# A change to a kernel

A Trainium2 kernel in raw Bass. Each change is traced through the code before it is run; then its result is given, and at the end why.

## The inputs

The reference program's inputs, by name, type and shape:

~~~text
x: float32 [4, 1024, 256]
ctx_768: float32 [4, 77, 192]
mask_BxS2_bk0: bool [4, 77]
L0_xattn_ln_x_g: float32 [192]
L0_xattn_ln_x_b: float32 [192]
L0_xattn_ln_l_g: float32 [256]
L0_xattn_ln_l_b: float32 [256]
L0_xattn_qn_g: float32 [64]
L0_xattn_kn_g: float32 [64]
L0_xattn_Wq: float32 [256, 256]
L0_xattn_Wkv: float32 [512, 192]
L0_xattn_Wlkv: float32 [512, 256]
L0_xattn_Wo: float32 [256, 256]
L0_xattn_bo: float32 [256]
L0_ffn_gate_w: float32 [64, 256]
L0_ffn_gate_bias: float32 [64]
L0_ffn_w_gate: float32 [64, 256, 128]
L0_ffn_w_up: float32 [64, 256, 128]
L0_ffn_w_down: float32 [64, 128, 256]
~~~

## The kernel

This version passes the check below. Parts that the changes do not touch are left out, as marked.

~~~python
from contextlib import ExitStack
import numpy as np
import concourse.bass as bass
from concourse import mybir
F32 = mybir.dt.float32
F32R = mybir.dt.float32r
BF16 = mybir.dt.bfloat16
U32 = mybir.dt.uint32
I32 = mybir.dt.int32
U8 = mybir.dt.uint8
ALU = mybir.AluOpType
ACT = mybir.ActivationFunctionType
AX = mybir.AxisListType
P = 128
B, S, D = 4, 1024, 256
NCTX, DCTX = 77, 192
H, DH = 4, 64
PR = H // 2
TPB = S // P
QT = 4
QW = QT * P
NKT = TPB + 1
NCP = NCTX + 1
NK = S + NCP
VW = DH + 1
VP = 3 * DH
NSC = 3
E, TOPK, G, TG, CAP = 64, 8, 8, 4, 256
# ... lines 29 to 38 left out
SIDE = 3
RING = 8
PLANES = 3
# ... lines 42 to 56 stand in the diff
        "qb": {"pe": 0.9, "act": 1.2}, "residual": {"pool": 3.2}, "proj": {"pe": 0.9, "dve": 1.1}, "store": {},
        "hn_scale": {"dve": 0.7}, "hn": {"act": 0.6}, "hn_turn": {"pe": 0.25, "act": 0.4},
        "logits": {"pe": 0.45, "act": 0.25}, "gates": {"dve": 0.9}, "group_sums": {"dve": 2.2}, "groups": {"dve": 0.9},
# ... lines 60 to 80 left out
ROOM = 1
# ... lines 82 to 85 left out
class Plan:
    def __init__(self):
        self.tasks, self.steps, self.blocks = [], [], []
        self.slots, self.load, self.at, self.newest, self.last_scatter = {}, {}, {}, {}, 0
# ... lines 90 to 112 left out
        for x, q, at in LAST_ROUTES:
# ... lines 114 to 153 left out
    def put(self, t, first, after=(), room=ROOM):
        first = max([first, self.newest.get(t[0], first)] + [self.at[k] + hop for k, hop in after])
        cost = COST[t[0]]
        def over(g):
            return max([0.0] + [self.load.get((e, g), 0.0) + c - SLOT for e, c in cost.items()])
        g = min(range(first, first + room + 1), key=over)
        self.slots.setdefault(g, []).append(t)
        for e, c in cost.items():
            self.load[(e, g)] = self.load.get((e, g), 0.0) + c
        self.at[t] = self.newest[t[0]] = g
        return g
    def chain(self, tasks, first, after=(), pace=0):
# ... lines 166 to 174 left out
    def keys(self, b, first, free, pace):
        begin = max(first, self.at[("stats", b, STATS_PIECES - 1)] + 1 if b else first)
        for pair in range(KEY_PAIRS):
            tiles = key_order(b)[2 * pair:2 * pair + 2]
            for j in tiles:
                n = key_order(b).index(j)
# ... lines 181 to 187 stand in the diff
            turned = [(("k_turn", b, key_order(b)[2 * pair - 1]), 1), (("ql", b, pair - 1), 1)] if pair else []
            self.put(("hi", b, pair), first, after + turned)
            self.put(("lo", b, pair), first, [(("hi", b, pair), 1)])
            if pair < KEY_PAIRS - 1:
                late = free if tiles[0] < QT else first
                self.put(("ql", b, pair), late, [(("lo", b, pair), 0)])
# ... lines 194 to 199 left out
    def maxima(self, blk, first, due):
# ... lines 201 to 207 left out
        after = [(("neg", *self.last_blk), 1)] if first > 0 else []
        for n, t in enumerate(tasks):
            made = [(("k_turn", b, QT * t[5] + QT - 1) if t[0] == "max" else ("mask_ctx", b), 1),
# ... lines 211 to 225 left out
        first = max(first, self.last_scatter)
# ... lines 227 to 230 left out
    def add(self, kind, *args):
# ... lines 232 to 257 left out
    def needs(self, t):
        kind = t[0]
        def made(b, j, each=NKT, of=1):
# ... lines 261 to 267 stand in the diff
            mine = key_order(b).index(j) // 2
        if kind == "z":
            yield "act", 0.6, [("stats", b, STATS_PIECES - 1, "dve")] + (
# ... lines 271 to 286 stand in the diff
        elif kind == "rs":
            b, pair, piece = t[1:]
            at = KEY_PAIRS * b + pair
            if piece == 0:
                done = [("v", b, j, "dve") for j in key_order(b)[2 * pair:2 * pair + 2]]
# ... lines 292 to 336 left out
        elif kind in ("max", "max_ctx"):
            b, x = t[1:3]
            made = [("k_turn", b, QT * t[5] + j, "act") for j in range(QT)] if kind == "max" else [("mask_ctx", b, "dve")]
# ... lines 340 to 386 left out
        elif kind in CHOICE:
# ... lines 388 to 456 left out
    def normed(self, at):
        b, pair = at // KEY_PAIRS, at % KEY_PAIRS
        return ("norm_q" if pair < KEY_PAIRS - 1 else "norm", b, pair, "pool")
    def schedule(self):
# ... lines 461 to 470 left out
        for n, t in enumerate(tasks):
            parts = list(self.needs(t))
# ... lines 473 to 484 left out
        filled = 0
        self.units = []
# ... lines 487 to 528 left out
def build(nc, a, out):
    with ExitStack() as ctx:
        def sem(name):
            return ctx.enter_context(nc.semaphore(name))
# ... lines 533 to 539 stand in the diff
                 "slots_made", "rows_made", "scattered0", "scattered1",
                 *[f"w_early{n}" for n in range(3)], *[f"w_loaded{n}" for n in range(W_BUFS)],
                 *[f"x_in{n}" for n in range(RING)], "rows_turned", "turned_copied", "gate_up", "silu_made", "h_made",
# ... lines 543 to 545 left out
def rsqrt(v, link, x, shifted, y, t, pieces=range(4)):
# ... lines 547 to 554 left out
def layernorm_stats(v, link, s, m, b, piece):
# ... lines 556 to 558 left out
    if piece < 3:
# ... lines 560 to 562 left out
        for j in range(3 * piece, 3 * piece + 3):
            src = m["xin"][:, j, :] if j < TPB else m["xctx"][:]
            rj = P if j < TPB else NCTX
            i = v.bn_stats(m["bn"][0:rj, j, :], src)
        link(i)
    elif piece == 3:
        for j in range(NKT):
            rj = P if j < TPB else NCTX
# ... lines 571 to 584 left out
    else:
        rsqrt(v, link, eps_v[:, lat], shifted[:, lat], scale2[:, lat], half[:, lat], (3,))
        link(v.tensor_tensor(scale[:, lat], scale[:, lat], scale2[:, lat], ALU.mult))
        v.scalar_tensor_tensor(m["ln_nb"][:], mean, -1.0, scale[:], ALU.mult, ALU.mult).then_inc(s["stats_done"], 1)
def program(nc, a, out, slot_rows, sums, s, ctx):
    def sb(name, shape, dt=F32):
        return ctx.enter_context(nc.sbuf_tensor(name, shape, dt))
    with ExitStack() as first:
        def sb_first(name, shape, dt=F32):
            return first.enter_context(nc.sbuf_tensor(name, shape, dt))
        pool_mem = sb_first("pool", [P, PR * NKT * VP + TPB * D + 4 * 2 * D])
        K = [sb_first("K0", [P, H, NK], F32R), sb_first("K1", [P, H, NK], F32R)]
        Q0, Q1 = sb_first("Q0", [P, H, QW], F32R), [sb_first("Q1a", [P, H, QW], F32R), sb_first("Q1b", [P, H, QW], F32R)]
        QL0 = sb_first("QL0", [P, H, QT, VW], F32R)
        QL1 = [sb_first(n, [P, H, QT, VW], F32R) for n in ("QL1a", "QL1b")]
        V1 = sb_first("V1", [P, PR, NKT, VP])
        probs = sb_first("probs", [P, NPR, 2, QW])
        oT = sb_first("oT", [P, PR, QW])
        xres = sb_first("xres", [P, QT, D])
        sq = sb_first("sq", [P, 2, 2 * H, DH])
# ... lines 605 to 617 stand in the diff
    gate_bias = sb("gate_bias_s", [P, E])
# ... lines 619 to 626 stand in the diff
    slot_base = sb("slot_base", [P, E])
    token_id = sb("token_id", [P, TPB])
# ... lines 629 to 647 stand in the diff
    mp = sb("mp", [P, 2, QT, 3])
    mx = sb("mx", [P, 2, QT])
    bnC, mvC = sb("bnC", [P, QT, 6]), sb("mvC", [P, QT, 2])
# ... lines 651 to 661 stand in the diff
    selb = sb("selb", [P, QT, E], BF16)
    carry = sb("carry", [P, QT + 1, E], BF16)
    wden = sb("wden", [P, QT])
    slot_idx = [sb("slot_idx0", [P, QT, 8], U32), sb("slot_idx1", [P, QT, 8], U32)]
    ps_s = ctx.enter_context(nc.psum_tensor("ps_s", [P, NSC, QW], F32))
    ps_o = ctx.enter_context(nc.psum_tensor("ps_o", [P, 2, QW], F32))
    ps_u = ctx.enter_context(nc.psum_tensor("ps_u", [P, SIDE, 512], F32))
    m = locals()
    def parts(t, count, size):
# ... lines 671 to 678 stand in the diff
    y_out = [k.rearrange("p (t d) -> p t d", t=2) for k in parts(V1_2, 6, 2 * D) + parts(oT_2, 2, 2 * D)]
    xT = [k.rearrange("p (c q) -> p c q", c=2) for k in parts(QL1b_2, 2, 2 * CAP)]
    silu, hid = parts(xres_2, 4, CAP)[0:2], parts(xres_2, 4, CAP)[2:4]
    size = NTOK // P // JOIN_PARTS * D
    sum_at = [parts(K1_2, 2, size) + parts(Q0_2, 1, size) + parts(Q1a_2, 1, size),
              parts(pool_2, 3, size) + parts(Kb_2, 1, size), parts(K0_2, 2, size) + parts(Kb_2, 2, size)[1:]
# ... lines 685 to 689 left out
    units, steps, blocks = plan.units, plan.steps, plan.blocks
# ... lines 691 to 708 left out
    def bank(u):
        return ps_u[:, unit_no[u] % SIDE, :]
    def wait_full(eng, u):
        eng.wait_ge(s["unit_full"], unit_no[u] + 1)
    def wait_empty(eng, u):
        eng.wait_ge(s["emptied_" + owner(u)], emptied[unit_no[u]])
# ... lines 715 to 718 left out
    def queries(b, x):
        return (Q0, QL0) if x == 0 else (Q1[b % 2], QL1[b % 2])
    quarters = st[:].rearrange("p c a (g e) d -> p (c a g) (e d)", e=2).rearrange("p k (f d) -> p k f d", f=4)
    def of_block(b, x, n, k):
        return (k // 2, 2 * n + k % 2) if (b, x) in BY_QUERIES else (n, k)
    def raw_pairs(at):
# ... lines 725 to 730 stand in the diff
        return (KEY_PAIRS - 1) * (at // KEY_PAIRS) + min(at % KEY_PAIRS + 1, KEY_PAIRS - 1)
    def keys_of(pair):
        return slice(2 * PR, of_tiles(pair).stop)
    def norms(r, at, pair):
        flat = r[:, at % 2].rearrange("p c a h -> p (c a h)")
        return flat if pair < KEY_PAIRS - 1 else flat[:, 2 * H:3 * H]
# ... lines 737 to 739 left out
    with ExitStack() as inner, nc.Block() as block:
        inner.enter_context(nc.allow_non_contiguous_dma(reason="small constants"))
        @block.sync
        def _(sp):
            def fill_slots(half):
                mine = slice(half * E // 2, (half + 1) * E // 2)
                sp.dma_start(slot_rows.rearrange("(e p t) r -> p e (t r)", p=P, t=2)[:, mine, :],
                             empty.rearrange("p t r -> p (t r)").unsqueeze(1).to_broadcast([P, E // 2, 2 * ROW])
                             ).then_inc(s["filled"], 16)
            def copy_kb(b, pr):
                for h in range(2 * pr, 2 * pr + 2):
                    high = slice(0, DH) if h % 2 == 0 else slice(DH, 2 * DH)
                    sp.dma_start(Kb[0:DH, h, 0:NK].bitcast(F32), K[b % 2][high, h, :].bitcast(F32)
# ... lines 753 to 761 stand in the diff
            sp.dma_start(kept[:, :, 0:NCTX], a["mask_row"].rearrange("b o n -> o b n").to_broadcast([P, B, NCTX])
                         ).then_inc(s["mask_loaded"], 16)
            sp.dma_start(bo[:], a["bo"].to_broadcast([P, D])).then_inc(s["misc_in"], 16)
            sp.dma_start(gate_bias[:], a["gate_bias"].to_broadcast([P, E])).then_inc(s["misc_in"], 16)
            sp.dma_start(wo[:], a["wo"]).then_inc(s["misc_in"], 16)
            sp.dma_start(gate[:], a["gate"]).then_inc(s["misc_in"], 16)
            sp.wait_ge(s["empty_made"], 1)
            fill_slots(0)
            for t in plan.order["sp"]:
                kind = t[0]
                if kind == "kv_done":
                    b = t[1]
                    wait_empty(sp, ("k_turn", b, NKT - 1))
                    sp.wait_ge(s["ctx_masked"], b + 1)
# ... lines 776 to 778 left out
                    if b == 0:
                        copy_kb(0, 1)
                        fill_slots(1)
                        sp.dma_start(out[NTOK:NTOK + DUMP, :].rearrange("(p t) d -> p t d", t=2),
                                     rows[1][:, 0:2, 0:D]).then_inc(s["filled"], 16)
                        for plane in sums:
                            sp.dma_start(plane.rearrange("(p t) d -> p t d", p=P),
                                         rows[1][:, 0:1, 0:D].to_broadcast([P, (NTOK + DUMP) // P, D])
                                         ).then_inc(s["filled"], 16)
                elif kind == "o_copy" and t[2:] == (1, 1):
# ... lines 789 to 792 left out
                    if b == B - 2:
                        sp.wait_ge(s["z_made"], NKT * B)
                        sp.wait_ge(s["lo_made"], KEY_PAIRS * B)
                        sp.wait_ge(s["ql_made"], (KEY_PAIRS - 1) * B)
                        for e in range(W_FREE[0]):
                            sp.dma_start(w_at[e], a["wexp"][e]).then_inc(s["w_early0"], 16)
                elif kind == "o_copy" and t[1:] == (B - 1, 0, PR - 1):
                    wait_block(sp, t[1:])
                    sp.wait_ge(s["squares_summed"], NKT * B)
                    for e in range(W_FREE[0], W_FREE[1]):
                        sp.dma_start(w_at[e], a["wexp"][e]).then_inc(s["w_early1"], 16)
                elif kind == "store":
                    b, x = t[1:]
                    wait_empty(sp, ("proj", b, x, QT - 1))
                    sp.dma_start(out_dram[b][:, QT * x:QT * x + QT, :], xres[:]).then_inc(s["x2_stored"], 16)
                elif kind == "residual":
                    b, x = t[1:]
                    before = 2 * b + x
                    if before:
                        sp.wait_ge(s["x2_stored"], 16 * before)
                        sp.wait_ge(s["hn_made"], QT * before)
                    sp.dma_start(xres[:], x_dram[b][:, QT * x:QT * x + QT, :]).then_inc(s["xres_loaded"], 16)
                elif kind == "x_next":
                    b = t[1]
                    sp.wait_ge(s["z_made"], NKT * b)
# ... lines 818 to 820 left out
            for e in range(W_FREE[1], W_FREE[2]):
                sp.dma_start(w_at[e], a["wexp"][e]).then_inc(s["w_early2"], 16)
# ... lines 823 to 829 left out
            for e in range(RING, E):
# ... lines 831 to 833 left out
                if later < E:
                    sp.dma_start(w_at[later % W_BUFS], a["wexp"][later]).then_inc(s[f"w_loaded{later % W_BUFS}"], 16)
            plane_v = [k[0:NTOK, :].rearrange("(n p t) d -> n p (t d)", p=P, t=NTOK // P // JOIN_PARTS)
                       for k in (out, *sums)]
            for plane in (*range(1, PLANES), 0):
                sp.wait_ge(s[f"added{plane}"], 32 * len(range(plane, E, PLANES)))
# ... lines 840 to 847 left out
        def _(pool):
            n_pool = 0
            def link(ins):
                nonlocal n_pool
                n_pool += 1
                ins.then_inc(s["pool_step"], 1)
                pool.wait_ge(s["pool_step"], n_pool)
            link(pool.memset(ident[:], 0.0))
            pool.affine_select(out=ident[:], in_=ident[:], compare_op=ALU.not_equal, fill=1.0, base=0,
                               pattern=[[-1, P]], channel_multiplier=1).then_inc(s["const_made"], 1)
            pool.memset(rows[1][:], 0.0)
            link(pool.memset(empty, 0.0))
            pool.iota(empty[:, :, D:D + 1], pattern=[[P, 2], [0, 1]], base=NTOK, channel_multiplier=1,
                      allow_small_or_imprecise_dtypes=True).then_inc(s["empty_made"], 1)
            pool.wait_ge(s["empty_made"], 1)
            link(pool.memset(Kb[DH:VW, :, :].bitcast(F32), 1.0))
            link(pool.memset(K[1][:, :, NK - 1:NK].bitcast(F32), 0.0))
            pool.memset(K[0][:, :, NK - 1:NK].bitcast(F32), 0.0).then_inc(s["pads_made"], 1)
            for v_ in V:
                pool.memset(v_[:, :, :, DH:2 * DH], 1.0).then_inc(s["pads_made"], 1)
            link(pool.memset(ones[:], 1.0))
            pool.affine_select(out=tri[:], in_=ones[:], compare_op=ALU.is_gt, fill=0.0, base=0, pattern=[[1, P]],
                               channel_multiplier=-1)
            pool.iota(slot_base[:], pattern=[[CAP, E]], base=1, channel_multiplier=0,
# ... lines 872 to 877 stand in the diff
                    pool.wait_ge(s["slots_made"], n + 1)
                    pool.wait_ge(s["rows_made"], n + 1)
                    pool.wait_ge(s["hn_made"], QT * (2 * b + x) + q + 1)
                    pool.wait_ge(s["filled"], 16 * FILLS)
# ... lines 882 to 887 left out
            for t in plan.order["pool"]:
                kind = t[0]
                if kind == "norm":
# ... lines 891 to 893 left out
                    if pair == KEY_PAIRS - 1:
                        rows_ = rows_[:, 2 * H:3 * H, :]
                    y = norms(rs_y, at, pair)
                    pool.wait_ge(s["rs_made"], at + 1)
                    i = pool.tensor_tensor(rows_, rows_, y.unsqueeze(2).to_broadcast([P, y.shape[1], DH]), ALU.mult)
                    if pair == KEY_PAIRS - 1:
# ... lines 900 to 913 stand in the diff
                    mine = keys_of(pair)
                    pool.wait_ge(s["hi_made"], at + 1)
                    pool.tensor_tensor(quarters[:, mine, 1:3, :], raw_pairs(at)[:, mine],
                                       quarters[:, mine, 0:4:3, :].bitcast(F32), ALU.subtract
                                       ).then_inc(s["lo_made"], 1)
                elif kind == "ql":
# ... lines 920 to 926 left out
                    for i in range(2):
                        mine = slice(PR * i, PR * (i + 1))
# ... lines 929 to 942 left out
            for e in range(E):
# ... lines 944 to 946 left out
                for t in range(2):
                    pool.indirect_dma_start(
# ... lines 949 to 951 left out
                        compute_op=ALU.add).then_inc(s[f"added{e % PLANES}"], 16)
        @block.tensor
        def _(pe):
            def free_bank(u):
                if unit_no[u] >= SIDE:
                    wait_empty(pe, units[unit_no[u] - SIDE])
            pe.wait_ge(s["const_made"], 1)
            for t in plan.order["pe"]:
# ... lines 960 to 962 left out
                if kind == "ln_turn":
                    b, j = t[1:]
                    w, rj = (P, rows_of(j)) if j < TPB else (DCTX // 2, NCTX)
                    at = made(b, j)
                    pe.wait_ge(s["z_made"], at + 1)
                    for c in range(2):
                        i = pe.transpose(bank(t)[0:w, c * P:c * P + rj], z[0:rj, at % 2, c * w:(c + 1) * w],
                                         ident[0:rj, 0:rj])
                    i.then_inc(s["unit_full"], 1)
                elif kind in ("qk", "v"):
# ... lines 973 to 992 stand in the diff
                    rj = rows_of(j)
                    at = made(b, j, KEY_PAIRS, 2)
                    pe.wait_ge(s["hi_made"], at + 1)
                    if kind == "k_turn":
# ... lines 997 to 1001 left out
                    i.then_inc(s["unit_full"], 1)
                elif kind == "max":
                    b, x, n, k, half = t[1:]
                    pr, tile = of_block(b, x, n, k)
                    if k == 0:
                        wait_empty(pe, ("k_turn", b, QT * half + QT - 1))
                        wait_empty(pe, ("q_turn", b, QT * x + QT - 1))
                    for i in range(2):
                        free_bank((*t, i))
                        pe.matmul(bank((*t, i))[:, :], queries(b, x)[0][:, 2 * pr + i, tile * P:(tile + 1) * P],
                                  K[b % 2][:, 2 * pr + i, half * 512:(half + 1) * 512], start=True, stop=True
                                  ).then_inc(s["unit_full"], 1)
                elif kind == "max_ctx":
                    b, x, n = t[1:]
                    pe.wait_ge(s["ctx_masked"], b + 1)
                    wait_empty(pe, ("q_turn", b, QT * x + QT - 1))
                    for i in range(2):
                        free_bank((*t, i))
                    for k in range(QT):
                        pr, tile = of_block(b, x, n, k)
                        for i in range(2):
# ... lines 1023 to 1027 left out
                            if k == QT - 1:
                                ins.then_inc(s["unit_full"], 1)
                elif kind == "qb":
# ... lines 1031 to 1033 left out
                    for hh in range(2):
# ... lines 1035 to 1039 left out
                        i.then_inc(s["unit_full"], 1)
                elif kind == "scores":
# ... lines 1042 to 1044 left out
                    if kt == 0:
                        wait_empty(pe, ("qb", b, x, pr, 1))
                        if x == 0:
                            pe.wait_ge(s[f"kb_copied{pr}"], 32 * (b + 1))
                            if b == 0:
                                pe.wait_ge(s["pads_made"], 2)
                    for hh in range(2):
                        h, u = 2 * pr + hh, 2 * n + hh
                        dst = ps_s[0:rk, u % NSC, :]
                        if u >= NSC:
                            pe.wait_ge(s["probs_made"], u - NSC + 1)
                        if (b, x) in BY_QUERIES:
                            for e in range(2):
                                h, mine = 2 * hh + e, slice(2 * P * e, 2 * P * (e + 1))
# ... lines 1059 to 1070 left out
                elif kind == "values":
# ... lines 1072 to 1079 left out
                    for hh in range(2):
                        pe.wait_ge(s["probs_made"], 2 * n + hh + 1)
                        if (b, x) in BY_QUERIES:
                            for e in range(2):
                                mine = slice(2 * P * e, 2 * P * (e + 1))
# ... lines 1085 to 1110 left out
                elif kind == "logits":
# ... lines 1112 to 1116 left out
                    i.then_inc(s["unit_full"], 1)
                elif kind == "pos":
                    n = pos_units.index(t)
                    if n == 0:
                        pe.wait_ge(s["const_made"], 2)
                    pe.wait_ge(s["sel_made"], n + 1)
                    first, end = t[3:]
                    for tile in range(first, end):
                        dst = bank(t)[:, tile * E:(tile + 1) * E]
# ... lines 1126 to 1129 left out
                    i.then_inc(s["unit_full"], 1)
# ... lines 1131 to 1165 left out
            for e in range(1, E):
                if e < E - 1:
                    turn(e + 1)
                gate_up(e)
                down(e - 1)
# ... lines 1171 to 1176 stand in the diff
                    wait_full(act, t)
                if kind == "z":
                    b, j = t[1:]
                    at = made(b, j)
# ... lines 1181 to 1186 stand in the diff
                    act.activation(z[0:rj, at % 2, 0:w], src, ACT.Identity, scale=ln_s[0:rj, j:j + 1],
                                   bias=ln_nb[0:rj, j:j + 1]).then_inc(s["z_made"], 1)
                elif kind == "ln_turn":
                    b, j = t[1:]
                    at = made(b, j)
                    rj = rows_of(j)
                    w = P if j < TPB else DCTX // 2
# ... lines 1194 to 1203 stand in the diff
                    b, j = t[1:]
                    rj = rows_of(j)
                    at, pair = made(b, j), made(b, j, KEY_PAIRS, 2)
                    c0 = 0 if j < TPB else 1
# ... lines 1208 to 1212 left out
                    src = bank(t)[0:rj, c0 * D:2 * D]
                    act.activation(raw[0:rj, pair % 2, c0:2, key_order(b).index(j) % 2].rearrange("p c h d -> p c (h d)"),
                                   src.rearrange("p (c d) -> p c d", d=D), ACT.Copy)
                    act.activation(sq[0:rj, at % 2, H * c0:2 * H, :], src, ACT.Square).then_inc(s["emptied_act"], 1)
                elif kind == "v":
                    b, j = t[1:]
                    rj = rows_of(j)
# ... lines 1220 to 1222 left out
                    act.activation(v_pairs[0:rj, :, j, 0:3:2, :], bank(t)[0:rj, 0:D].rearrange(
                        "p (g k d) -> p g k d", g=PR, k=2), ACT.Copy).then_inc(s["emptied_act"], 1)
                elif kind == "hi":
                    b, pair = t[1:]
                    at = KEY_PAIRS * b + pair
                    act.wait_ge(s["normed"], at + 1)
                    if at:
                        wait_full(act, ("k_turn", b, key_order(b)[2 * pair - 1]) if pair else ("k_turn", b - 1, TPB))
                        c, before = (b, pair - 1) if pair else (b - 1, KEY_PAIRS - 2)
                        wait_full(act, ("q_turn", c, key_order(c)[2 * before + 1]))
# ... lines 1233 to 1235 left out
                    mine = of_tiles(pair)
                    act.activation(quarters[:, mine, 0:4:3, :], raw_pairs(at)[:, mine], ACT.Copy
                                   ).then_inc(s["hi_made"], 1)
                elif kind == "q_turn":
                    b, j = t[1:]
                    dst, _ = queries(b, j // QT)
# ... lines 1242 to 1246 left out
                elif kind == "k_turn":
                    b, j = t[1:]
                    rj = rows_of(j)
# ... lines 1250 to 1252 left out
                elif kind == "qb":
# ... lines 1254 to 1257 left out
                    for hh in range(2):
                        wait_full(act, (*t, hh))
                        act.activation(qbT[n % 2][:, hh, :], bank((*t, hh))[0:VW, :], ACT.Copy
                                       ).then_inc(s["emptied_act"], 1)
                elif kind == "scores":
                    b, x, pr, kt = t[1:]
# ... lines 1264 to 1269 stand in the diff
                    for hh in range(2):
                        u = 2 * n + hh
                        act.wait_ge(s["scores_full"], u + 1)
                        if kt < TPB:
                            act.activation(probs[:, n % NPR, hh, :], ps_s[:, u % NSC, :], ACT.Exp
# ... lines 1275 to 1278 left out
                elif kind == "o_copy":
# ... lines 1280 to 1286 left out
                    for hh in range(2):
                        mine, other = slice(DH * hh, DH * (hh + 1)), slice(DH * (1 - hh), DH * (2 - hh))
# ... lines 1289 to 1295 left out
                elif kind == "hn":
# ... lines 1297 to 1299 left out
                    if tile == 0:
                        if b == 0:
                            act.wait_ge(s["filled"], 16 * FILLS)
# ... lines 1303 to 1306 left out
                elif kind == "hn_turn":
# ... lines 1308 to 1310 left out
                    act.activation(hnT[:, n % 2, :, :], bank(t)[:, 0:2 * P].rearrange("p (c q) -> p c q", c=2),
                                   ACT.Copy).then_inc(s["emptied_act"], 1)
# ... lines 1313 to 1318 left out
            def copy(e):
# ... lines 1320 to 1322 left out
                act.activation(xT[e % 2], ps_x[:, e % 2, :, :], ACT.Copy).then_inc(s["turned_copied"], 1)
# ... lines 1324 to 1336 left out
        def _(v):
            n_vec = 0
            def link(ins):
                nonlocal n_vec
                n_vec += 1
                ins.then_inc(s["vec_step"], 1)
                v.wait_ge(s["vec_step"], n_vec)
            v.memset(carry[:], 0.0)
            v.memset(g4[:], 3e38)
            v.memset(mv[:], 1.0)
# ... lines 1347 to 1356 stand in the diff
            v.tensor_scalar(masked[:], kept[:], 0.0, None, ALU.is_equal).then_inc(s["mask_made"], 1)
            n_part = 0
            for t in plan.order["dve"]:
# ... lines 1360 to 1370 left out
                elif kind == "v":
                    b, j = t[1:]
                    at, pair = made(b, j), made(b, j, KEY_PAIRS, 2)
                    wait_empty(v, ("qk", b, j))
# ... lines 1375 to 1378 left out
                elif kind == "rs":
# ... lines 1380 to 1382 left out
                    if piece == 0:
                        v.wait_ge(s["squares_summed"], NKT * b + min(2 * pair + 2, NKT))
                        if at >= 2:
                            v.wait_ge(s["normed"], at - 1)
# ... lines 1387 to 1396 left out
                elif kind == "mask_ctx":
                    b = t[1]
                    wait_empty(v, ("k_turn", b, TPB))
                    wait_empty(v, ("k_turn", b, 0))
                    if b == 0:
                        v.wait_ge(s["pads_made"], 2)
# ... lines 1403 to 1413 stand in the diff
                        v.tensor_reduce(mp[:, i, :, 2:3], bank((*t, i))[:, 0:QT * NCP].rearrange("p (q k) -> p q k", q=QT),
                                        AX.X, ALU.max).then_inc(s["emptied_vec"], 1)
# ... lines 1416 to 1427 left out
                elif kind == "scale":
                    b, x, pr, half = t[1:]
                    mine = slice(2 * P * half, 2 * P * (half + 1))
# ... lines 1431 to 1438 left out
                    v.tensor_tensor(out_, out_, sums_, ALU.mult).then_inc(s["o_scaled"], 1)
# ... lines 1440 to 1447 left out
                elif kind == "hn_scale":
                    b, x, piece, q0, q1 = t[1:]
                    mine = slice(q0, q1)
# ... lines 1451 to 1609 left out
~~~

## The check

Each version is built for the chip and then run in the instruction-level simulator with its race detector on. The run must end, and the outputs must be finite and agree with the reference within bounds. A version can fail by a data race, a semaphore race, a deadlock, NaN or inf, wrong values, a read of memory that it has not written, or a refusal by the build. The simulator fills memory that was never written with NaN and refuses most reads of bytes that still belong to an earlier tile.

## Change 1, to the kernel above

~~~diff
--- before.py
+++ after.py
@@ -42,15 +42,15 @@
 JOIN_PARTS = 4
 W_FREE = (16, 22, 39)
 W_BUFS = W_FREE[-1]
-NPR = 3
+NPR = 2
 KEY_PAIRS = (NKT + 1) // 2
 NORMED = {(B - 1, 0): ((0, 2), (2, 4)), (B - 1, 1): ((0, 2), (2, 3), (3, 4))}
 CHOSEN = {(B - 1, 0): ((0, 2), (2, 4))}
 BY_QUERIES = ((B - 1, 1),)
 def key_order(b):
     return (0, 1, 2, 3, 4, 5, 6, 7, TPB) if b == 0 else (4, 5, 6, 7, 0, 1, 2, 3, TPB)
-COST = {"z": {"act": 0.6}, "ln_turn": {"pe": 0.25, "act": 0.95}, "qk": {"pe": 1.75, "act": 1.2},
-        "v": {"pe": 0.9, "act": 0.4, "dve": 0.7}, "rs": {"dve": 0.7}, "norm": {"pool": 1.8}, "norm_q": {"pool": 1.5},
+COST = {"z": {"act": 0.6}, "ln_turn": {"pe": 0.25, "act": 0.95}, "qk": {"pe": 1.3, "act": 1.2}, "split": {"pool": 1.3},
+        "v": {"pe": 0.66, "act": 0.4, "dve": 0.7}, "rs": {"dve": 0.7}, "norm": {"pool": 1.8}, "norm_q": {"pool": 1.5},
         "hi": {"act": 1.7}, "lo": {"pool": 1.3}, "ql": {"pool": 1.8}, "q_turn": {"pe": 0.45, "act": 0.6},
         "k_turn": {"pe": 0.45, "act": 0.6}, "kv_done": {}, "stats": {"dve": 0.9}, "x_next": {},
         "max": {"pe": 0.45, "dve": 1.4}, "max_ctx": {"pe": 0.95, "dve": 1.0}, "mask_ctx": {"dve": 1.3}, "neg": {"dve": 0.4},
@@ -181,7 +181,9 @@
                 self.put(("z", b, j), begin + int(pace * n), [(("v", b, key_order(b)[n - 2]), 1)] if n >= 2 else [])
                 self.put(("ln_turn", b, j), first, [(("z", b, j), 1)])
                 read = [(("lo", b, pair - 2), 1), (("ql", b, pair - 2), 1)] if pair >= 2 else []
-                self.put(("qk", b, j), first, [(("ln_turn", b, j), 1)] + read)
+                if j < TPB:
+                    self.put(("split", b, j), first, [(("ln_turn", b, j), 1)])
+                self.put(("qk", b, j), first, [(("split" if j < TPB else "ln_turn", b, j), 1)] + read)
                 self.put(("v", b, j), first, [(("qk", b, j), 1)])
             after = self.chain([("rs", b, pair, n) for n in range(4)], first, [(("v", b, tiles[-1]), 1)])
             after = self.chain([("norm", b, pair)] + ([("norm_q", b, pair)] if pair < KEY_PAIRS - 1 else []), first, after)
@@ -261,7 +263,7 @@
             return each * b + key_order(b).index(j) // of
         def tile_at(at):
             return at // NKT, key_order(at // NKT)[at % NKT]
-        if kind in ("z", "ln_turn", "qk", "v", "q_turn", "k_turn"):
+        if kind in ("z", "ln_turn", "split", "qk", "v", "q_turn", "k_turn"):
             b, j = t[1:]
             at, pair = made(b, j), made(b, j, KEY_PAIRS, 2)
             two_before = tile_at(at - 2) if at >= 2 else None
@@ -271,16 +273,20 @@
                 [("ln_turn", *two_before, "pe")] if two_before else [])
         elif kind == "ln_turn":
             yield "pe", 0.25, [("z", b, j, "act")]
-            yield "act", 0.85, [(*t, "pe")] + ([("v", *two_before, "pe")] if two_before else [])
+            before = tile_at(at - 1) if at else None
+            read = [("split", *before, "pool") if before[1] < TPB else ("v", *before, "pe")] if at else []
+            yield "act", 0.85, [(*t, "pe")] + read
+        elif kind == "split":
+            yield "pool", 1.3, [("ln_turn", b, j, "act")] + ([("v", *two_before, "pe")] if two_before else [])
         elif kind == "qk":
-            yield "pe", 1.75 if j < TPB else 0.9, [("ln_turn", b, j, "act")]
+            yield "pe", 1.3 if j < TPB else 0.9, [("split", b, j, "pool") if j < TPB else ("ln_turn", b, j, "act")]
             free = []
             if pair >= 2:
                 c, k = (pair - 2) // KEY_PAIRS, (pair - 2) % KEY_PAIRS
                 free = [("lo", c, k, "pool"), ("ql", c, min(k, KEY_PAIRS - 2), "pool")]
             yield "act", 1.25 if j < TPB else 0.8, [(*t, "pe")] + free + ([("v", *two_before, "dve")] if two_before else [])
         elif kind == "v":
-            yield "pe", 0.9, [("qk", b, j, "pe")]
+            yield "pe", 0.66 if j < TPB else 0.9, [("qk", b, j, "pe")]
             yield "act", 0.4, [(*t, "pe")] + ([("values", b - 2, 1, PR - 1, NKT - 1, "pe")] if b >= 2 else [])
             yield "dve", 0.67, [("qk", b, j, "act")] + (
                 [("rs", (pair - 2) // KEY_PAIRS, (pair - 2) % KEY_PAIRS, 3, "dve")] if pair >= 2 else [])
@@ -533,7 +539,7 @@
         slot_rows = nc.dram_tensor("slot_rows", [E * CAP, ROW], F32).ap()
         sums = [nc.dram_tensor(f"sum{n}", [NTOK + DUMP, D], F32).ap() for n in range(1, PLANES)]
         names = ["x_loaded", "ctx_loaded", "wqkv_in", "wkvx_in", "qk_g_in", "misc_in", "mask_loaded", "mask_made", "ctx_masked",
-                 "const_made", "empty_made", "pads_made", "filled", "vec_step", "pool_step", "stats_done", "z_made", "unit_full",
+                 "const_made", "empty_made", "pads_made", "filled", "vec_step", "pool_step", "stats_done", "z_made", "split_made", "w_split", "unit_full",
                  "emptied_act", "emptied_vec", "squares_summed", "rs_made", "normed", "hi_made", "lo_made", "ql_made",
                  "kb_copied0", "kb_copied1", "neg_made", "scores_full", "probs_made", "values_done",
                  "o_copied", "o_scaled", "xres_loaded", "xres_based", "x2_stored", "hn_scaled", "hn_made", "sel_made",
@@ -605,13 +611,13 @@
         st = sb_first("st", [P, 2, 2, H, 2 * DH], F32R)
         Kb = sb_first("Kb", [VW, H, NK], F32R)
         qbT = [sb_first("qbT0", [VW, 2, QW], F32R), sb_first("qbT1", [VW, 2, QW], F32R)]
-        wqkv = sb_first("wqkv_s", [P, 2, 3 * D])
+        wqkv = [sb_first(n, [P, 2, 3 * D], F32R) for n in ("wqkv_hi", "wqkv_lo")]
         wkvx = sb_first("wkvx_s", [DCTX // 2, 2, 2 * D])
         rows = [sb_first("rows0", [P, QT, ROW]), sb_first("rows1", [P, QT, ROW])]
-        reused = (pool_mem, *K, Q0, *Q1, QL0, *QL1, V1, probs, oT, xres, sq, st, Kb, *qbT, wqkv, wkvx, *rows)
+        reused = (pool_mem, *K, Q0, *Q1, QL0, *QL1, V1, probs, oT, xres, sq, st, Kb, *qbT, *wqkv, wkvx, *rows)
         sizes = [int(np.prod(k.shape[1:])) for k in reused]
     (pool_2, K0_2, K1_2, Q0_2, Q1a_2, Q1b_2, QL0_2, QL1a_2, QL1b_2, V1_2, probs_2, oT_2, xres_2, sq_2, st_2,
-     Kb_2, qbT0_2, qbT1_2, wqkv_2, wkvx_2, rows0_2, rows1_2) = (
+     Kb_2, qbT0_2, qbT1_2, wqkv_2, wqkv_lo_2, wkvx_2, rows0_2, rows1_2) = (
         sb(f"again{n}", [P, size]) for n, size in enumerate(sizes))
     wo = sb("wo_s", [P, PR, D])
     gate = sb("gate_s", [P, 2, E])
@@ -619,8 +625,7 @@
     bo = sb("bo_s", [P, D])
     ln_g, ln_b = sb("ln_g_s", [P, 2]), sb("ln_b_s", [P, 2])
     lx_g, lx_b = sb("lx_g_s", [DCTX // 2, 2]), sb("lx_b_s", [DCTX // 2, 2])
-    qk_g = sb("qk_g_s", [P, 2 * DH])
-    gam = sb("gam", [P, H, DH])
+    gam = sb("gam", [P, DH])
     ident = sb("ident", [P, P])
     tri = sb("tri", [P, P], BF16)
     ones = sb("ones_b", [P, P], BF16)
@@ -629,19 +634,23 @@
     x_at, raw_at = PR * NKT * VP, PR * NKT * VP + TPB * D
     V = [pool_mem[:, 0:x_at].rearrange("p (g t d) -> p g t d", g=PR, t=NKT), V1[:]]
     den = sb("den", [P, QW])
+    staged = probs[:].rearrange("p n h q -> p (n h q)")
+    wqkv_raw = staged[:, 0:2 * 3 * D].rearrange("p (c d) -> p c d", c=2)
+    qk_g = staged[:, 2 * 3 * D:2 * 3 * D + 2 * DH]
     xin = pool_mem[:, x_at:raw_at].rearrange("p (t d) -> p t d", t=TPB)
     xctx = sb("xctx", [NCTX, DCTX])
     mask_u8 = sb("mask_u8", [NCTX, B], U8)
     mask_bias = sb("mask_bias", [NCTX, B])
     kept, masked = sb("kept", [P, B, NCP], U8), sb("masked", [P, B, NCP], U8)
-    ctx_first = sb("ctx_first", [P, H, NCP])
     bn = sb("bn", [P, NKT, 6])
     mv = sb("mv", [P, NKT, 2])
     st_v, st_t, st_r = (sb(n, [P, NKT]) for n in ("st_v", "st_t", "st_r"))
     st_i = sb("st_i", [P, NKT], U32)
     ln_s, ln_nb = sb("ln_s", [P, NKT]), sb("ln_nb", [P, NKT])
     z = sb("z", [P, 2, D])
-    lnT = sb("lnT", [P, 2, 2, P])
+    ctx_first = z[:].rearrange("p n d -> p (n d)")[:, 0:H * NCP].rearrange("p (h k) -> p h k", h=H)
+    lnT = sb("lnT", [P, 2, P])
+    lnS = sb("lnS", [P, 2, 2, 2, P], F32R)
     raw = pool_mem[:, raw_at:].rearrange("p (s c a h d) -> p s c a h d", s=2, c=2, a=2, h=H)
     rs_v, rs_y, rs_t = (sb(n, [P, 2, 2, 2, H]) for n in ("rs_v", "rs_y", "rs_t"))
     rs_i = sb("rs_i", [P, 2, 2, 2, H], U32)
@@ -651,11 +660,11 @@
     c_v, c_y, c_t, c_nb = (sb(n, [P, QT]) for n in ("c_v", "c_y", "c_t", "c_nb"))
     c_i = sb("c_i", [P, QT], U32)
     hnT = sb("hnT", [P, 2, 2, P])
-    sc, sfc, rep, sel, wsel = (sb(n, [P, QT, E]) for n in ("sc", "sfc", "rep", "sel", "wsel"))
+    sc, sfc, rep, wsel = (sb(n, [P, QT, E]) for n in ("sc", "sfc", "rep", "wsel"))
     th, key = sb("th", [P, QT, E]), wsel
     hi4, lo4 = (rep[:, :, k:k + 32].rearrange("p q (g e) -> p q g e", g=G) for k in (0, 32))
     hi2, lo2, mid2 = (key[:, :, k:k + 16].rearrange("p q (g e) -> p q g e", g=G) for k in (0, 16, 32))
-    hi1, lo1, mid1 = (sel[:, :, k:k + 8].rearrange("p q (g e) -> p q g e", g=G) for k in (0, 8, 16))
+    hi1, lo1, mid1 = (rep[:, :, k:k + 8].rearrange("p q (g e) -> p q g e", g=G) for k in (0, 8, 16))
     gs, pen = (sb(n, [P, QT, G]) for n in ("gs", "pen"))
     gm8, v8, k8, adj = (sb(n, [P, QT, 8]) for n in ("gm8", "v8", "k8", "adj"))
     g4, gr = sb("g4", [P, QT, 8]), sb("gr", [P, QT, 8])
@@ -671,8 +680,8 @@
         return [t[:, size * n:size * (n + 1)] for n in range(count)]
     w_at = parts(pool_2, 8, 3 * D) + parts(K0_2, 5, 3 * D) + parts(Q1a_2, 2, 3 * D) + parts(QL1a_2, 1, 3 * D)
     w_at += parts(Q0_2, 2, 3 * D) + parts(QL0_2, 1, 3 * D) + parts(sq_2, 1, 3 * D) + parts(st_2, 2, 3 * D)
-    w_at += parts(K1_2, 5, 3 * D) + parts(Kb_2, 5, 3 * D) + parts(probs_2, 4, 3 * D) + parts(Q1b_2, 2, 3 * D)
-    w_at += parts(qbT1_2, 1, 3 * D)
+    w_at += parts(K1_2, 5, 3 * D) + parts(Kb_2, 5, 3 * D) + parts(probs_2, 2, 3 * D) + parts(Q1b_2, 2, 3 * D)
+    w_at += parts(qbT1_2, 1, 3 * D) + parts(wqkv_lo_2, 2, 3 * D)
     xr = parts(wqkv_2, 2, 2 * ROW) + parts(wkvx_2, 1, 2 * ROW) + parts(rows0_2, 2, 2 * ROW)
     xr += parts(rows1_2, 2, 2 * ROW) + parts(qbT0_2, 1, 2 * ROW)
     xr = [k.rearrange("p (t r) -> p t r", t=2) for k in xr]
@@ -725,6 +734,8 @@
         return raw[:, at % 2].rearrange("p c a (g e) d -> p (c a g) e d", e=2)
     def made(b, j, each=NKT, of=1):
         return each * b + key_order(b).index(j) // of
+    def split_no(b, j):
+        return TPB * b + key_order(b).index(j)
     def of_tiles(pair):
         return slice(0, 4 * PR) if pair < KEY_PAIRS - 1 else slice(2 * PR, 3 * PR)
     def ql_count(at):
@@ -753,9 +764,9 @@
                                  ).then_inc(s[f"kb_copied{pr}"], 16)
             sp.dma_start(xin, x_dram[0]).then_inc(s["x_loaded"], 16)
             sp.dma_start(xctx[:], a["ctx"][0]).then_inc(s["ctx_loaded"], 16)
-            for dst, src in ((ln_g, a["ln_g"]), (ln_b, a["ln_b"]), (wqkv, a["wqkv"])):
-                sp.dma_start(dst[:], src).then_inc(s["wqkv_in"], 16)
-            sp.dma_start(qk_g[:], a["qk_g"].to_broadcast([P, 2 * DH])).then_inc(s["qk_g_in"], 16)
+            for dst, src in ((ln_g[:], a["ln_g"]), (ln_b[:], a["ln_b"]), (wqkv_raw, a["wqkv"])):
+                sp.dma_start(dst, src).then_inc(s["wqkv_in"], 16)
+            sp.dma_start(qk_g, a["qk_g"].to_broadcast([P, 2 * DH])).then_inc(s["qk_g_in"], 16)
             for dst, src in ((lx_g, a["lx_g"]), (lx_b, a["lx_b"]), (wkvx, a["wkvx"])):
                 sp.dma_start(dst[:], src).then_inc(s["wkvx_in"], 16)
             sp.dma_start(mask_u8[:], a["mask_col"].rearrange("b n o -> n (b o)")).then_inc(s["mask_loaded"], 16)
@@ -872,6 +883,8 @@
                       allow_small_or_imprecise_dtypes=True)
             pool.iota(token_id[:], pattern=[[P, TPB]], base=0, channel_multiplier=1,
                       allow_small_or_imprecise_dtypes=True).then_inc(s["const_made"], 1)
+            pool.wait_ge(s["w_split"], 1)
+            pool.tensor_tensor(wqkv[1][:], wqkv_raw, wqkv[0][:].bitcast(F32), ALU.subtract).then_inc(s["w_split"], 1)
             def scatter(b, x, q, k):
                 n = part_no[(b, x, q)]
                 if k == 0:
@@ -900,14 +913,23 @@
                         i.then_inc(s["normed"], 1)
                     else:
                         link(i)
+                elif kind == "split":
+                    b, j = t[1:]
+                    at = made(b, j)
+                    wait_empty(pool, ("ln_turn", b, j))
+                    if at >= 2:
+                        wait_full(pool, [u for u in units if u[0] == "v"][at - 2])
+                    whole, high, low = lnT[:], lnS[:, at % 2, 0], lnS[:, at % 2, 1]
+                    link(pool.tensor_copy(high, whole))
+                    pool.tensor_tensor(low, whole, high.bitcast(F32), ALU.subtract).then_inc(s["split_made"], 1)
                 elif kind == "norm_q":
                     b, pair = t[1:]
                     at = KEY_PAIRS * b + pair
-                    mine = raw[:, at % 2, 0].rearrange("p a h d -> p a (h d)")
+                    mine = raw[:, at % 2, 0].rearrange("p a h d -> p (a h) d")
                     if at == 0:
                         pool.wait_ge(s["pads_made"], 2)
-                    pool.tensor_tensor(mine, mine, gam[:].rearrange("p h d -> p (h d)").unsqueeze(1).to_broadcast(
-                        [P, 2, H * DH]), ALU.mult).then_inc(s["normed"], 1)
+                    pool.tensor_tensor(mine, mine, gam[:].unsqueeze(1).to_broadcast(
+                        [P, 2 * H, DH]), ALU.mult).then_inc(s["normed"], 1)
                 elif kind == "lo":
                     b, pair = t[1:]
                     at = KEY_PAIRS * b + pair
@@ -973,20 +995,28 @@
                     b, j = t[1:]
                     rj = rows_of(j)
                     at = made(b, j)
-                    wait_empty(pe, ("ln_turn", b, j))
+                    if j < TPB:
+                        pe.wait_ge(s["split_made"], split_no(b, j) + 1)
+                    else:
+                        wait_empty(pe, ("ln_turn", b, j))
                     w = P if j < TPB else DCTX // 2
-                    if b == 0 and kind == "qk" and j in (key_order(b)[0], TPB):
-                        pe.wait_ge(s["wqkv_in" if j < TPB else "wkvx_in"], 16 * 3)
+                    if b == 0 and kind == "qk" and j == key_order(b)[0]:
+                        pe.wait_ge(s["w_split"], 2)
+                    if b == 0 and kind == "qk" and j == TPB:
+                        pe.wait_ge(s["wkvx_in"], 16 * 3)
                     if kind == "qk":
                         dst = bank(t)[0:rj, 0:2 * D] if j < TPB else bank(t)[0:rj, D:2 * D]
                     else:
                         dst = bank(t)[0:rj, 0:D]
+                    mine = slice(0, 2 * D) if kind == "qk" else slice(2 * D, 3 * D)
                     for c in range(2):
                         if j < TPB:
-                            rhs = wqkv[:, c, 0:2 * D] if kind == "qk" else wqkv[:, c, 2 * D:3 * D]
+                            for n, (rows_part, w_part) in enumerate(((0, 0), (0, 1), (1, 0))):
+                                i = pe.matmul(dst, lnS[:, at % 2, rows_part, c, :], wqkv[w_part][:, c, mine],
+                                              start=(c == 0 and n == 0), stop=(c == 1 and n == 2))
                         else:
                             rhs = wkvx[:, c, 0:D] if kind == "qk" else wkvx[:, c, D:2 * D]
-                        i = pe.matmul(dst, lnT[0:w, at % 2, c, 0:rj], rhs, start=(c == 0), stop=(c == 1))
+                            i = pe.matmul(dst, lnT[0:w, c, 0:rj], rhs, start=(c == 0), stop=(c == 1))
                     i.then_inc(s["unit_full"], 1)
                 elif kind in ("q_turn", "k_turn"):
                     b, j = t[1:]
@@ -1171,6 +1201,8 @@
             down(E - 1)
         @block.scalar
         def _(act):
+            act.wait_ge(s["wqkv_in"], 16 * 3)
+            act.activation(wqkv[0][:], wqkv_raw, ACT.Copy).then_inc(s["w_split"], 1)
             for t in plan.order["act"]:
                 kind = t[0]
                 if kind in ("ln_turn", "qk", "v", "q_turn", "k_turn", "hn_turn", "logits"):
@@ -1181,6 +1213,8 @@
                     rj, w = rows_of(j), (D if j < TPB else DCTX)
                     if j == key_order(b)[0]:
                         act.wait_ge(s["stats_done"], b + 1)
+                        if b:
+                            act.wait_ge(s["ctx_masked"], b)
                     if at >= 2:
                         wait_full(act, [u for u in units if u[0] == "ln_turn"][at - 2])
                     src = xin[:, j, :] if j < TPB else xctx[:]
@@ -1194,10 +1228,14 @@
                     g_, b_ = (ln_g, ln_b) if j < TPB else (lx_g, lx_b)
                     if b == 0 and j in (key_order(b)[0], TPB):
                         act.wait_ge(s["wqkv_in" if j < TPB else "wkvx_in"], 16 * 3)
-                    if at >= 2:
-                        wait_full(act, [u for u in units if u[0] == "v"][at - 2])
+                    if at:
+                        before = (b, key_order(b)[at % NKT - 1]) if at % NKT else (b - 1, TPB)
+                        if before[1] < TPB:
+                            act.wait_ge(s["split_made"], split_no(*before) + 1)
+                        else:
+                            wait_full(act, ("v", *before))
                     for c in range(2):
-                        i = act.activation(lnT[0:w, at % 2, c, 0:rj], bank(t)[0:w, c * P:c * P + rj], ACT.Identity,
+                        i = act.activation(lnT[0:w, c, 0:rj], bank(t)[0:w, c * P:c * P + rj], ACT.Identity,
                                            scale=g_[:, c:c + 1], bias=b_[:, c:c + 1])
                     i.then_inc(s["emptied_act"], 1)
                 elif kind == "qk":
@@ -1264,6 +1302,9 @@
                     n = step_no[t[1:]]
                     if n >= NPR:
                         act.wait_ge(s["values_done"], n - NPR + 1)
+                    if n == 0:
+                        act.wait_ge(s["w_split"], 2)
+                        act.wait_ge(s["pads_made"], 4)
                     if b == 0 and kt == TPB:
                         act.wait_ge(s["mask_made"], 1)
                     rk = rows_of(kt)
@@ -1347,10 +1388,8 @@
             for piece in range(STATS_PIECES):
                 layernorm_stats(v, link, s, m, 0, piece)
             v.wait_ge(s["qk_g_in"], 16)
-            for h in range(H):
-                i = v.scalar_tensor_tensor(gam[:, h, :], qk_g[:, 0:DH], DH ** -0.5, qk_g[:, DH:2 * DH], ALU.mult,
-                                           ALU.mult)
-            i.then_inc(s["pads_made"], 1)
+            v.scalar_tensor_tensor(gam[:], qk_g[:, 0:DH], DH ** -0.5, qk_g[:, DH:2 * DH], ALU.mult, ALU.mult
+                                   ).then_inc(s["pads_made"], 1)
             v.wait_ge(s["mask_loaded"], 32)
             v.tensor_scalar(mask_bias[:], mask_u8[:], BIG, -BIG, ALU.mult, ALU.add)
             link(v.memset(kept[:, :, NCTX:NCP], 0))
@@ -1403,11 +1442,11 @@
                         v.wait_ge(s["mask_made"], 1)
                     ctx_keys, first_key = K[b % 2][:, :, S:NK], K[b % 2][:, :, 0:1].bitcast(F32)
                     by_head = (P, H, NCP)
-                    link(v.tensor_tensor(ctx_first[:], first_key.to_broadcast(by_head),
+                    link(v.tensor_tensor(ctx_first, first_key.to_broadcast(by_head),
                                          masked[:, b, :].unsqueeze(1).to_broadcast(by_head), ALU.mult))
                     link(v.tensor_tensor(ctx_keys, ctx_keys.bitcast(F32), kept[:, b, :].unsqueeze(1).to_broadcast(by_head),
                                          ALU.mult))
-                    v.tensor_tensor(ctx_keys, ctx_keys.bitcast(F32), ctx_first[:], ALU.add).then_inc(s["ctx_masked"], 1)
+                    v.tensor_tensor(ctx_keys, ctx_keys.bitcast(F32), ctx_first, ALU.add).then_inc(s["ctx_masked"], 1)
                 elif kind == "max_ctx":
                     for i in range(2):
                         wait_full(v, (*t, i))
~~~

### Trace

1. Hunks in order.
 - `NPR` goes 3→2. COST gains `split` on pool.
 - `keys` places `split` between `ln_turn` and `qk`.
 - `needs` gains `split`, and the ACT part of `ln_turn` depends on the previous tile.
 - New semaphores are `split_made` and `w_split`.
 - `wqkv` becomes two F32R tensors. The reuse names gain `wqkv_lo_2`.
 - `qk_g` and the raw weights move into `probs`. `gam` loses its head axis.
 - `ctx_first` moves into `z`. `lnT` drops to one slot, and `lnS` is new.
 - `sel` goes, and `hi1, lo1, mid1` move into `rep`.
 - `w_at` takes 2 parts of `probs` and 2 of `wqkv_lo_2`.
 - DMA targets, the pool weight split, the `split` task, `norm_q`, the PE `qk`/`v` matmuls, ACT waits, the DVE `gam` op and `mask_ctx` follow.

2. Staging in `probs`. Its row is 2·2·512 = 2048 floats. `wqkv_raw` takes 0–1535 and `qk_g` 1536–1663, so both fit. ACT waits `wqkv_in` 48, the full count of three DMAs, then writes `wqkv[0]` and raises `w_split` to 1. Pool waits 1, reads raw and high, writes low, and raises it to 2. PE waits 2 before its first `qk`. No engine can meet these waits early, since only ACT and then pool increment.

3. Can the first Exp overwrite staged bytes still being read? At `n == 0` ACT waits `w_split` 2, so both weight readers have finished. It also waits `pads_made` 4. The increments are one for K, two for the two entries of V, and one for `gam`: 4 in all. Thus 4 means DVE has read `qk_g`. Closed by `act.wait_ge(s["pads_made"], 4)`.

4. `gam` readers: `norm_q` waits only `pads_made` 2, which pool's own three increments can meet. Does that leave `gam` unordered? The preceding `norm` waits `rs_made`, which DVE raises after the `gam` op. The linked `rs` operations stand behind `gam` on DVE, whose queue the Trainium skill's PSUM page calls strict FIFO, and `link` makes DVE wait for them, so the `rs` increment follows `gam`. The shapes agree: `mine` is [P, 8, 64] and `gam` broadcasts to [P, 2·H, 64].

5. `lnT`, single slot. Tile 0: ACT writes with no wait for an earlier reader; split 0 waits `emptied_act` for that unit, copies all [P, 2, P] and raises `split_made` to 1. Tile 1: ACT waits `split_no` + 1 = 1. Tile 8 (context): ACT waits split 7, count 8, and writes 96 rows by 77 columns; PE reads `lnT` directly after `wait_empty`. Tile 9 (b=1, j=4): `before` is (0, 8), so ACT waits the context `v` unit full, which follows its `qk` on PE. Tile 10: `split_no(1,4)` = 8, wait 9. The counts follow the order of the splits.

6. `lnS`, two slots. Split at=2 waits `v` of tile 0. At=9 uses slot 1, last used by at=7, and waits `v` of at=7. At=10 uses slot 0, last used by at=6, and waits `v` of at=8, later on PE in program order. Inside `split`, the high copy is linked before the subtract reads it. PE waits `split_made` for both `qk` and `v`; the removed `wait_empty` on `ln_turn` is covered, as pool waited on it before splitting.

7. Matmuls. Stationary operand is [128, 128] F32R, moving is [128, 512] or [128, 256] F32R, output one bank. `start` holds only for c=0, n=0 and `stop` for c=1, n=2, so six products accumulate: high·high, high·low, low·high over two chunks. The dropped low·low term is tiny. The context path keeps start and stop per chunk. Pool touches SBUF only.

8. `ctx_first` in `z`: 4·78 = 312 floats of 512, spanning slot 0 and part of slot 1. Does `mask_ctx(b)` overwrite a live `z`? It waits `k_turn(b, TPB)` emptied, which follows hi, norm, `qk` and the context `ln_turn`; PE order puts every `ln_turn` transpose of block b before it. Does `z(b+1)` land too early? The first `z` of block 1 waits `ctx_masked` 1, and of block 3 waits 3, each raised by the last reader of `ctx_first`. Ordered both ways.

9. Could that new ACT wait deadlock? `mask_ctx(b-1)` needs ACT's `k_turn(b-1, TPB)`. The `z` entry in `needs` shows no `mask_ctx` dependency, so ACT order rests on the plan. `begin` follows `stats` of block b, which follows a load gated on all `z` of block b-1; that alone does not put it after `k_turn`. The start slot of `keys(b)` is in lines left out. The later tiles of `key_order(1)` reuse Q0, which points to keys running beside the previous block's attention, after its masks. Not closed by a printed line; no cycle is shown either.

10. `NPR` = 2. Exp(n) waits `values_done` n-1. Scores n+3, second half (u = 2n+7), waits `probs_made` 2n+5, which needs Exp(n+2) and so values n. Only a PE lead of three steps before values would stall; the schedule is left out, and three score banks favour a shorter lead.

11. Weight buffers: 8+5+2+1 = 16; +2+1+1+2 = 22; +5+5+2+2+1+2 = 39, matching `W_FREE`. 2048 floats hold two parts of 768, and `wqkv_lo` 1536 holds exactly two. The unpack order matches `*qbT, *wqkv, wkvx, *rows`. `wqkv_lo`'s last reader is a `v` of block 3, ahead on PE of the last attention; the exact gate of the third load is left out.

12. `hi1` over `rep`: columns 0–23 overlap `hi4`. The `group_sums` body is left out; the names suggest 4 reduces to 2 in `key`, then to 1, so `hi4` is dead by then. Any other use of `sel` is also unseen.

13. Space per partition: probs -4096, wqkv +6144, qk_g -512, gam -768, ctx_first -1248, lnT -1024, lnS +4096, sel -1024, net +1568 bytes. The total cannot be formed.

14. Forecast: no fault follows from the printed lines. The riskiest new access is `ctx_first` inside `z`, closed against a race by `act.wait_ge(s["ctx_masked"], b)`; the residual risk is that this wait stalls ACT, a deadlock. A pass is expected.

Verdict before the run: it passes the check (chance of passing: 73 in 100).

### Result

The version deadlocked.

~~~text
DeadlockException: Deadlock detected!
simulate(): machine quiescent with 9 timeline(s) still parked — deadlock:
  Core 0: ACT waits for DVE, DVE waits for ACT.
  Core 0: ACT is stuck at I-8052 (EventSemaphore, just before kernel.py:1221): ctx_masked (Sem108) is 1 and must be >= 2. DVE I-10554 (TensorTensor, kernel.py:1449) would add 1, but comes 3 instructions after I-10549, where DVE is stuck; 2 more instructions would add to it.
  Core 0: DVE is stuck at I-10549 (EventSemaphore, just before kernel.py:1445): emptied_act (Sem120) is 103 and must be >= 104. ACT I-8057 (Activation, kernel.py:1288) would add 1, but comes 3 instructions after I-8052, where ACT is stuck; 168 more instructions would add to it.
  Core 0: PE is stuck at I-3408 (Matmult, kernel.py:1097): probs_made (Sem132) is 60 and must be >= 61. ACT I-8060 (Activation, kernel.py:1315) would add 1, but comes 5 instructions after I-8052, where ACT is stuck; 227 more instructions would add to it.
  Core 0: SP is stuck at I-93 (EventSemaphore, just before kernel.py:763): emptied_act (Sem120) is 103 and must be >= 104. ACT I-8057 (Activation, kernel.py:1288) would add 1, but comes 3 instructions after I-8052, where ACT is stuck; 168 more instructions would add to it.
  Core 0: PL is stuck at I-566 (EventSemaphore, just before kernel.py:923): emptied_act (Sem120) is 103 and must be >= 105. ACT I-8057 (Activation, kernel.py:1288) would add 1, but comes 3 instructions after I-8052, where ACT is stuck; 168 more instructions would add t
~~~

## Trying a fix

Step 9 left this wait open; the message, cut in PL's line, decides it. ACT stops before a `z` of block 2 for `ctx_masked` 2. Only `mask_ctx` of block 1 raises it, and DVE stands inside it, needing `emptied_act` 104. ACT's increment from 103 is the `k_turn` at I-8057, behind the wait at I-8052. PL's 105 is the next `ln_turn`. Moving `ctx_first` into `z` forced the wait `act.wait_ge(s["ctx_masked"], b)`, which nothing shown in the plan supports. A repair can let `z` run without `mask_ctx`. Dropping the wait alone would race; replanning rests on left-out lines; a separate tensor costs 1248 bytes. Fusing multiply and add needs no `ctx_first` at all.

~~~diff
--- before.py
+++ after.py
@@ -649,5 +649,4 @@
     ln_s, ln_nb = sb("ln_s", [P, NKT]), sb("ln_nb", [P, NKT])
     z = sb("z", [P, 2, D])
-    ctx_first = z[:].rearrange("p n d -> p (n d)")[:, 0:H * NCP].rearrange("p (h k) -> p h k", h=H)
     lnT = sb("lnT", [P, 2, P])
     lnS = sb("lnS", [P, 2, 2, 2, P], F32R)
@@ -1214,6 +1213,4 @@
                     if j == key_order(b)[0]:
                         act.wait_ge(s["stats_done"], b + 1)
-                        if b:
-                            act.wait_ge(s["ctx_masked"], b)
                     if at >= 2:
                         wait_full(act, [u for u in units if u[0] == "ln_turn"][at - 2])
@@ -1441,11 +1438,12 @@
                         v.wait_ge(s["pads_made"], 2)
                         v.wait_ge(s["mask_made"], 1)
-                    ctx_keys, first_key = K[b % 2][:, :, S:NK], K[b % 2][:, :, 0:1].bitcast(F32)
+                    ctx_keys = K[b % 2][:, :, S:NK]
                     by_head = (P, H, NCP)
-                    link(v.tensor_tensor(ctx_first, first_key.to_broadcast(by_head),
-                                         masked[:, b, :].unsqueeze(1).to_broadcast(by_head), ALU.mult))
                     link(v.tensor_tensor(ctx_keys, ctx_keys.bitcast(F32), kept[:, b, :].unsqueeze(1).to_broadcast(by_head),
                                          ALU.mult))
-                    v.tensor_tensor(ctx_keys, ctx_keys.bitcast(F32), ctx_first, ALU.add).then_inc(s["ctx_masked"], 1)
+                    for h in range(H):
+                        i = v.scalar_tensor_tensor(K[b % 2][:, h, S:NK], masked[:, b, :], K[b % 2][:, h, 0:1].bitcast(F32),
+                                                   K[b % 2][:, h, S:NK].bitcast(F32), ALU.mult, ALU.add)
+                    i.then_inc(s["ctx_masked"], 1)
                 elif kind == "max_ctx":
                     for i in range(2):
~~~

With no temporary in `z`, the removed wait has nothing left to protect, and ACT can reach the `k_turn` that DVE needs. The linked multiply by `kept` precedes four in-place operations on disjoint heads; the last raises `ctx_masked` once, so every count stays. The products and sums are the same. New risks are the U8 first operand in `scalar_tensor_tensor` and a later fault the deadlock hid, such as the third weight load. No memory is added, so a pass is likely. Chance of passing: 80 in 100.

The patched version passed the check.

The run confirms that the cycle is gone and the values stay in bounds; it was not run on a chip. The patch cures the fault without adding order: `ctx_first` in `z` is given up as an alias, while its memory stays saved. In exchange, `mask_ctx` issues five DVE instructions instead of three. "Only `mask_ctx` of block 1 raises it" is too strong: each block's `mask_ctx` adds one, and block 1's gives count 2.

## Why change 1 failed

The deciding rule, from code and message: a wait in an engine's in-order stream must not depend on a later instruction of that stream. Before the change `ctx_first` had a tensor of its own, so `z` needed no order after `mask_ctx`. A chip would hang too; the Trainium skill's hang page names unsatisfiable semaphore waits as a usual cause (not run).

The trace in hindsight. Step 9 found the right wait and the missing dependency, then let it go: "Not closed by a printed line; no cycle is shown either." The forecast of a pass assumed that the plan would still put `k_turn` first. Step 9's remark that Q0 reuse points to keys running "after its masks" had no line behind it, and the message shows it false for block 2, whose first `z` stands ahead of the `k_turn` that block 1's mask needs.

Printed lines gave that assumption no support. Besides `first`, whose value is in lines left out, `begin` asks only for the last `stats` piece. For n = 0 `put` gets an empty list, and `needs` names no `mask_ctx` for `z`. The new waits on `split` were entered in `needs`; this recurring one was not. Step 8 had already set out the other half, that `mask_ctx` waits for ACT's `k_turn`, but ended at "Ordered both ways", which settles the race and not progress. Step 14 then called a pass on a residual risk it had itself named.

Step 10's suspected stall through `NPR` is not this fault: PE's parked `scores` wait on an Exp that stands behind the stopped `z` in ACT's stream. The patched version keeps `NPR = 2`.

To carry over. When a change adds a semaphore wait, for instance because a buffer is folded into another, check that the planner which orders each engine's stream keeps that order, by the same dependency or through others; otherwise the wait can stand ahead of the instruction that leads to its own increment.
